# A change to a kernel

A Trainium2 kernel in raw Bass. Each change is traced through the code before it is run; then its result is given, and at the end why.

## The inputs

From the reference program:

~~~python
kernel_name = 'mk_xattn_ffn_d2_seqx_r4_0936c1'
~~~

The reference program's inputs, by name, type and shape:

~~~text
x: float32 [4, 512, 512]
ctx_2048: float32 [4, 1601, 512]
mask_BxS2_ik0: int32 [4, 1601]
L0_xattn_wq: float32 [512, 512]
L0_xattn_bq: float32 [512]
L0_xattn_wkv: float32 [1024, 512]
L0_xattn_bkv: float32 [1024]
L0_xattn_wp: float32 [512, 512]
L0_xattn_bp: float32 [512]
L0_ffn_W1: float32 [2048, 512]
L0_ffn_W2: float32 [512, 2048]
L1_xattn_Wq: float32 [512, 512]
L1_xattn_bq: float32 [512]
L1_xattn_Wk: float32 [512, 512]
L1_xattn_bk: float32 [512]
L1_xattn_Wv: float32 [512, 512]
L1_xattn_bv: float32 [512]
L1_xattn_Wo: float32 [512, 512]
L1_xattn_bo: float32 [512]
L1_xattn_ln_gamma: float32 [512]
L1_xattn_ln_beta: float32 [512]
L1_xattn_residual_scale: float32 []
L1_ffn_W_up: float32 [512, 512]
L1_ffn_W_down: float32 [512, 512]
L1_ffn_W_gate: float32 [8, 512]
L1_ffn_W_expert: float32 [512, 512]
~~~

## The kernel

This version passes the check below. Parts that the changes do not touch are left out, as marked.

~~~python
from contextlib import ExitStack
from itertools import chain
import concourse.bass as bass
from concourse import mybir
F32 = mybir.dt.float32
F32R = mybir.dt.float32r
BF16 = mybir.dt.bfloat16
I32 = mybir.dt.int32
ALU = mybir.AluOpType
ACT = mybir.ActivationFunctionType
AX = mybir.AxisListType
P = 128
B, S, D, T, H, FF, NE = 4, 512, 512, 1601, 16, 2048, 8
DH = D // H
KT = D // P
RT = S // P
HPG = P // DH
NG = H // HPG
UNITS = B * NG
TT = -(-T // P)
TP = T + T % 2
TROWS = [min(P, T - P * i) for i in range(TT)]
KCH = [(0, 402), (402, 400), (802, 400), (1202, 400)]
MCH, MW, MV = [0, 400, 800, 1200], 402, 401
FT = FF // P
MAGIC = 12582912.0
ROOT = float(DH) ** 0.5
# ... lines 28 to 42 left out
        self.sem, self.n = sem, 0
# ... lines 44 to 53 left out
class Norm:
    def __init__(self, sbuf, sem, tag):
# ... lines 56 to 60 left out
        self.var_ready, self.root_ready = sem(f"var_ready_{tag}"), sem(f"root_ready_{tag}")
def build(nc, a, out):
    with ExitStack() as stack:
        V, A, M, G, Y = nc.vector, nc.scalar, nc.tensor, nc.gpsimd, nc.sync
        psum = stack.enter_context(nc.psum_tensor("psum", [P, 8, 512], F32))
        bank = lambda i: psum[:, i, :]
# ... lines 67 to 78 left out
        k_hi = [scratch(f"k_hi{n}", (UNITS, P, TP)) for n in range(2)]
        k_lo = [scratch(f"k_lo{n}", (UNITS, P, TP)) for n in range(2)]
# ... lines 81 to 92 left out
            def sem(name):
                mine.append(scope.enter_context(nc.semaphore(name)))
                return mine[-1]
# ... lines 96 to 101 left out
        def load(dst, src, sem):
            dst, src = (x.bitcast(F32) if x.dtype == F32R else x for x in (dst, src))
            Y.dma_start(dst, src).then_inc(sem, 16)
# ... lines 105 to 113 left out
        def row_products(dst, columns):
            for r in range(RT):
                m = M.matmul(dst[:, r * P:(r + 1) * P], columns[:, r:r + 1].to_broadcast([P, P]), ident[:],
                             start=True, stop=True)
            return m
        def norm_on_dve(own, nm, rows, normed, turn, done):
            for k in range(RT):
                s = own.after(V.bn_stats(nm.stats[:, k, :], rows[:, k, :]))
            yield
            V.wait_ge(own.sem, s)
            for k in range(RT):
                s = own.after(V.bn_aggr(nm.mv[:, k, :], nm.stats[:, k, :]))
            V.wait_ge(own.sem, s)
            V.tensor_scalar(nm.ve[:], nm.mv[:, :, 1], EPS, None, ALU.add).then_inc(nm.var_ready, 1)
            yield
            yield
            V.wait_ge(nm.root_ready, turn + 1)
            s = own.after(V.tensor_tensor(nm.t[:], nm.r[:], nm.r[:], ALU.mult))
            V.wait_ge(own.sem, s)
            s = own.after(V.tensor_tensor(nm.t[:], nm.t[:], nm.ve[:], ALU.mult))
            V.wait_ge(own.sem, s)
            s = own.after(V.tensor_scalar(nm.t[:], nm.t[:], -0.5, 1.5, ALU.mult, ALU.add))
            V.wait_ge(own.sem, s)
            s = own.after(V.tensor_tensor(nm.r[:], nm.r[:], nm.t[:], ALU.mult))
            V.wait_ge(own.sem, s)
            for k in range(RT):
                last = V.tensor_scalar(normed[:, k, :], rows[:, k, :], nm.mv[:, k, 0:1], nm.r[:, k:k + 1],
# ... lines 141 to 147 left out
        def root_on_pool(nm, turn):
            G.wait_ge(nm.var_ready, turn + 1)
            G.tensor_tensor(nm.r[:], nm.ve[:], minus_half[:], ALU.pow).then_inc(nm.root_ready, 1)
        def quantise_on_dve(own, rows, scale, recip, done):
            s = own.after(V.tensor_reduce(scale[:], rows[:], AX.X, ALU.max, apply_absolute_value=True))
# ... lines 153 to 169 left out
        G.memset(ident[:], 0.0).then_inc(G_done, 1)
        G.wait_ge(G_done, 1)
        G.affine_select(out=ident[:], in_=ident[:], compare_op=ALU.not_equal, fill=1.0,
# ... lines 173 to 175 left out
        class SplitWeights:
            def __init__(self, sem, stage, tag):
                self.stage, self.tiles = stage, []
                self.landed = [sem(f"{tag}_landed{i}") for i in range(len(stage))]
# ... lines 180 to 189 left out
            def on_sp(self, j):
# ... lines 191 to 194 left out
                elif before >= 0:
                    Y.wait_ge(self.lo_dve, before // 2 + 1)
                load(self.stage[i][:, 0:w], src, self.landed[i])
            def on_act(self, j):
                _, hi, _, w = self.tiles[j]
                i = j % len(self.stage)
                A.wait_ge(self.landed[i], 16 * (j // len(self.stage)) + 16)
                A.activation(hi, self.stage[i][:, 0:w], ACT.Copy).then_inc(self.hi_done, 1)
# ... lines 203 to 208 left out
            def on_pool(self, j):
                _, hi, lo, w = self.tiles[j]
                if j % 2:
                    G.wait_ge(self.hi_done, j + 1)
                    G.tensor_tensor(lo, self.stage[j % len(self.stage)][:, 0:w], f32(hi),
# ... lines 214 to 220 left out
        def kv_and_q_projection(context, rows, next_k, next_q, win_max):
            with ExitStack() as scope:
# ... lines 223 to 227 left out
                spare = next_k[1][:].rearrange("p j t -> p (j t)")
                spare = [spare[:, i * KT * D:(i + 1) * KT * D].rearrange("p (k c) -> p k c", c=D) for i in range(3)]
                layer_0 = {"wk0_hi": spare[0], "wk0_lo": spare[1], "wv0_hi": spare[2], "wv0_lo": next_q[1][:]}
# ... lines 231 to 238 left out
                c_hi, c_lo = sbuf("ctx_hi", [P, KT, TP], F32R), sbuf("ctx_lo", [P, KT, TP], F32R)
                kt_hi = [sbuf(f"kt_hi{i}", [P, TP], F32R) for i in range(2)]
                kt_lo = [sbuf(f"kt_lo{i}", [P, TP], F32R) for i in range(2)]
                bk = [sbuf(f"bk{n}", [P, KT]) for n in range(2)]
                bv = [sbuf(f"bv{n}", [P, D]) for n in range(2)]
                nm = Norm(sbuf, sem, "q0")
# ... lines 245 to 253 left out
                ctx_hi_done, ctx_lo_done = sem("ctx_hi_done"), sem("ctx_lo_done")
                tile_done, k_hi_done, evicted = sem("tile_done"), sem("k_hi_done"), sem("evicted")
                k_stored = [sem(f"k_stored{i}") for i in range(2)]
                v_stored = [sem(f"v_stored{i}") for i in range(4)]
                rows_landed, normed, coded = sem("rows_landed"), sem("normed"), sem("coded")
                stepped_ps, stepped = sem("stepped_ps"), sem("stepped")
# ... lines 260 to 266 stand in the diff
                four = lambda ap: ap.rearrange("p (f c) -> p f c", c=P)
                halved = [(a["w1_t"][k * P:(k + 1) * P, c * D:(c + 1) * D],
                           *(d[NG * c:NG * (c + 1), :, k, :].rearrange("f p c -> p f c") for d in (w1_hi_d, w1_lo_d)))
                          for c in range(FF // D) for k in range(KT)]
# ... lines 271 to 282 stand in the diff
                    j, rest = divmod(i, RT * 2)
                    return j, rest // 2, rest % 2
                def query_ticks(b):
                    return 24 if b < B - 1 else 24 - EARLIER
# ... lines 287 to 294 left out
                def split_index(b, k, c):
                    return (b * KT + k) * len(KCH) + c
                def tile_index(b, n, inner):
                    return b * TILES + n * (TILES // 2) + inner
# ... lines 299 to 306 left out
                def pe_program():
                    def weight_turns():
                        for _ in range(LATE - 1):
# ... lines 310 to 318 left out
                    def maxima():
                        for _ in range(MAXIMA_AT):
                            yield
                        M.wait_ge(unit_0_landed, 16 * 6)
# ... lines 323 to 336 stand in the diff
                        slot, free = q_banks.take(("step", b))
                        if free:
                            M.wait_ge(*free)
                        M.wait_ge(coded, job(b) + 1)
# ... lines 341 to 351 left out
                        for g in range(NG):
# ... lines 353 to 358 left out
                            q_banks.freed_by(q_scaled, b * NG + g + 1)
# ... lines 360 to 376 left out
                    for b in range(B):
                        side = side_work(b, weight_turns, q_of, projection_weight)
                        more = maxima() if b == B - 1 else iter(())
                        first = []
                        for c in range(len(KCH)):
                            slot, free = kv_banks.take(tile_index(b, 0, c), among=kv_slots(b))
                            if free:
                                M.wait_ge(*free)
                            kv_banks.freed_by(evicted, tile_index(b, 0, c) + 1)
                            first.append(slot)
                        for k in range(KT):
                            if b == 0:
                                weights.wait_on_pe(k + 1)
                            for c, (c0, cw) in enumerate(KCH):
                                M.wait_ge(ctx_lo_done, split_index(b, k, c) + 1)
                                m = products(bank(first[c])[:, 0:cw], k_terms(0, 0, k, c0, cw),
                                             start=k == 0, stop=k == KT - 1)
                                if k == KT - 1:
                                    m.then_inc(tile_done, 1)
                        for n in range(2):
                            if b == 0:
                                weights.wait_on_pe((2 * n + 1) * KT)
                            for g in range(NG):
                                for c, (c0, cw) in enumerate(KCH):
                                    if n == g == 0:
                                        continue
                                    i = tile_index(b, n, g * len(KCH) + c)
# ... lines 404 to 409 left out
                                    products(bank(slot)[:, 0:cw], terms).then_inc(tile_done, 1)
                                    kv_banks.freed_by(evicted, i + 1)
                                    next(side, None)
                                    next(more, None)
# ... lines 414 to 416 left out
                            for t, height in enumerate(TROWS):
                                i = tile_index(b, n, NG * len(KCH) + t)
# ... lines 419 to 425 left out
                                products(bank(slot)[0:height, :], terms).then_inc(tile_done, 1)
                                kv_banks.freed_by(evicted, i + 1)
                                next(side, None)
                                next(more, None)
                        for _ in chain(side, more):
                            pass
                def act_program():
                    def weight_turns():
                        for _ in range(LATE - 1):
                            yield
                        for k in range(KT):
                            A.wait_ge(turned_ps, k + 1)
                            A.activation(wt[:, k, :], bank(q_banks.where["wq", k]), ACT.Copy).then_inc(turned, 1)
                            yield
                    def halves():
# ... lines 441 to 443 left out
                        for n in range(len(halved)):
                            yield
                            yield
                            A.wait_ge(h_landed, 16 * (n + 1))
                            if n:
                                A.wait_ge(h_stored, 32 * n)
# ... lines 450 to 455 stand in the diff
                        A.wait_ge(stepped_ps, b + 1)
                        if b == 0:
                            weights.wait_staged(A)
                        if b:
                            A.wait_ge(q_scaled, b * NG)
                        if b == WP - 1:
                            A.wait_ge(wp_stored, 32)
                        A.activation(step_row[:], bank(q_banks.where["step", b]), ACT.Copy).then_inc(stepped, 1)
# ... lines 464 to 466 left out
                        for k in range(KT):
                            A.wait_ge(turned_ps, KT * job(b) + k + 1)
                            A.activation(xq_t[:, k, :], bank(q_banks.where["turn", b, k]),
                                         ACT.Copy).then_inc(turned, 1)
                            yield
                    def projection_weight():
# ... lines 473 to 475 left out
                        for k in range(KT):
                            A.wait_ge(turned_ps, KT * WP + k + 1)
                            A.activation(xq_t[:, k, :], bank(q_banks.where["wp", k]), ACT.Copy).then_inc(turned, 1)
                            yield
                        A.wait_ge(q_scaled, (WP - 1) * NG)
                        A.wait_ge(w_row_ps, 1)
                        A.activation(step_row[:], bank(q_banks.where["w_row"]), ACT.Copy).then_inc(w_row_done, 1)
# ... lines 483 to 488 stand in the diff
                            if b == 0:
                                weights.on_act(k)
                            A.wait_ge(ctx_landed[k], 16 * b + 16)
                            for c0, cw in KCH:
                                end = min(c0 + cw, T)
                                A.activation(c_hi[:, k, c0:end], raw[k][:, c0:end], ACT.Copy).then_inc(ctx_hi_done, 1)
                        if b == 0:
                            A.wait_ge(biases, 16 * 5)
                        for n in range(2):
                            for g in range(NG):
# ... lines 499 to 501 left out
                                for c, (c0, cw) in enumerate(KCH):
                                    i = tile_index(b, n, g * len(KCH) + c)
                                    A.wait_ge(tile_done, i + 1)
# ... lines 505 to 510 stand in the diff
                                next(side, None)
                                next(beside, None)
                        for _ in side:
                            pass
                    for _ in beside:
                        pass
                def dve_program():
                    def weight_turns():
                        V.wait_ge(rows_landed, 16)
                        yield from quantise_on_dve(own, rows, w_step, w_recip, coded)
                        for _ in range(LATE - 5):
                            yield
                    def halves():
# ... lines 524 to 526 left out
                        for n in range(len(halved)):
# ... lines 528 to 531 left out
                            for _ in range(JOB_TICKS - 2):
                                yield
                    def q_of(b):
# ... lines 535 to 537 left out
                        yield from norm_on_dve(own, nm, rows, rows, b, normed)
# ... lines 539 to 541 left out
                        yield from quantise_on_dve(own, rows, step, recip, coded)
# ... lines 543 to 545 left out
                        for g in range(NG):
# ... lines 547 to 550 left out
                            V.scalar_tensor_tensor(out=full[:], in0=bank(q_banks.where["q", b, g]),
                                                   scalar=w_step[:, g:g + 1], in1=step_row[:],
                                                   op0=ALU.mult, op1=ALU.mult).then_inc(q_scaled, 1)
                            if u:
                                V.wait_ge(q_stored, 32 * u)
                            V.wait_ge(q_scaled, u + 1)
# ... lines 557 to 563 left out
                    def projection_weight():
                        V.wait_ge(rows_landed, 16 * (WP + 1))
                        yield from quantise_on_dve(own, rows, p_step, p_recip, coded)
                    def maxima():
                        for _ in range(MAXIMA_AT):
                            yield
# ... lines 570 to 578 stand in the diff
                    V.memset(f32(c_lo[:, :, T:TP]), 0.0).then_inc(padded, 1)
                    beside = halves()
                    for b in range(B):
                        side = side_work(b, weight_turns, q_of, projection_weight)
                        more = maxima() if b == B - 1 else iter(())
                        if b:
                            V.wait_ge(tile_done, b * TILES)
                        for k in range(KT):
                            if b == 0:
                                weights.on_dve(k)
                            for c, (c0, cw) in enumerate(KCH):
                                end = min(c0 + cw, T)
                                V.wait_ge(ctx_hi_done, split_index(b, k, c) + 1)
                                V.tensor_tensor(c_lo[:, k, c0:end], raw[k][:, c0:end], f32(c_hi[:, k, c0:end]),
                                                ALU.subtract).then_inc(ctx_lo_done, 1)
                        if b == 0:
                            V.wait_ge(biases, 16 * 5)
                        for n in range(2):
                            for g in range(NG):
# ... lines 598 to 600 left out
                                for c, (c0, cw) in enumerate(KCH):
                                    i = tile_index(b, n, g * len(KCH) + c)
# ... lines 603 to 607 left out
                                    if n or g:
                                        next(side, None)
                                        next(beside, None)
                                        next(more, None)
                            if b == n == 0:
                                weights.wait_staged(V)
                            for t, height in enumerate(TROWS):
                                i = tile_index(b, n, NG * len(KCH) + t)
                                v = v_index(b, n, t)
                                V.wait_ge(tile_done, i + 1)
# ... lines 618 to 623 left out
                                next(more, None)
                        for _ in chain(side, more):
                            pass
                    for _ in beside:
                        pass
                def pool_program():
                    for j in range(len(weights.tiles)):
# ... lines 631 to 644 stand in the diff
                            weights.on_sp(j)
                            yield
                        for _ in range(FIRST_JOB - len(weights.tiles) + len(weights.stage)):
                            yield
                        for n, (src, hi, lo) in enumerate(halved):
# ... lines 650 to 652 left out
                            for _ in range(JOB_TICKS - 1):
# ... lines 654 to 658 left out
                    def q_of(b):
                        if b == 0:
                            for _ in range(LATE + 6):
# ... lines 662 to 676 left out
                        if b == WP - 2:
                            for _ in range(12):
                                yield
                            Y.wait_ge(turned, KT * (WP + 1))
# ... lines 681 to 710 stand in the diff
                    load(bq[:], a["bq0"], biases)
                    for n in range(2):
                        load(bk[n][:], a[f"bk{n}"], biases)
# ... lines 714 to 718 left out
                    for b in range(B):
                        side = q_of(b)
                        more = next_units() if b == B - 1 else iter(())
                        next(side, None)
                        for n in range(2):
                            for g in range(NG):
                                u, s = k_turn(b, n, g), k_turn(b, n, g) % 2
                                for _ in range(len(KCH) - 1):
                                    next(side, None)
                                    next(more, None)
# ... lines 729 to 732 left out
                                Y.wait_ge(evicted, tile_index(b, n, g * len(KCH) + 3) + 1)
                                store(k_lo[n][b * NG + g], kt_lo[s][:], k_stored[s])
                                if b + 1 < B and n == 0:
                                    Y.wait_ge(ctx_lo_done, split_index(b, g, 3) + 1)
                                    load(raw[g][:], a["ctx_t"][b + 1][g * P:(g + 1) * P, :], ctx_landed[g])
                                next(side, None)
                                next(more, None)
                                if n or g:
                                    next(beside, None)
                            for t, height in enumerate(TROWS):
                                v = v_index(b, n, t)
                                Y.wait_ge(evicted, tile_index(b, n, NG * len(KCH) + t) + 1)
                                store(v_rows[n][b][t * P:t * P + height, :], v_out[v % 4][0:height, :], v_stored[v % 4])
                                next(side, None)
                                next(more, None)
                                next(beside, None)
                        for _ in chain(side, more):
                            pass
                    for _ in beside:
                        pass
# ... lines 753 to 759 left out
                    Y.wait_ge(unit_1_landed, 16 * 6)
# ... lines 761 to 766 left out
        def attention_0(next_k, next_q, win_max):
            NQ, NSLOT, NPROBS, LAG, CLOSE_AT, TURN_AT, WINDOWS = 3, 3, 8, 2, 4, 11, 3
            LAST_SUM = 1
            with ExitStack() as scope:
                sbuf = allocator(scope)
                sem, close = opened(scope)
                k_st = [*next_k, sbuf("k_st02", [P, HPG, TP], F32R)]
                q_st = [*next_q, sbuf("q_st02", [P, HPG, S], F32R)]
# ... lines 775 to 777 left out
                ones = sbuf("ones0", [P, DH])
# ... lines 779 to 784 left out
                set_up, rows_set = sem("set_up"), sem("rows_set")
# ... lines 786 to 791 left out
                max_ps, max_done, columns = sem("max_ps"), sem("max_done"), sem("columns")
                turned_ps, turned = sem("turned_ps"), sem("turned")
                score_banks, windows = Banks((0, 1, 7)), Banks((1, 2))
                window = lambda slot: psum[:, 2 * slot:2 * slot + 2, :]
# ... lines 796 to 822 left out
                def pe_program():
                    def max_of(u, i):
# ... lines 825 to 830 left out
                        for w in range(2):
                            start = MCH[2 * c + w]
                            m = M.matmul(window(slot)[:, w, 0:MW], q_st[s][0:96, j, r * P:(r + 1) * P],
                                         k_st[s][0:96, j, start:start + MW], start=True, stop=True)
                        m.then_inc(max_ps, 1)
                        windows.freed_by(max_done, max_window(u, i) + 1)
# ... lines 837 to 853 left out
                        m.then_inc(closed_ps, 1)
                        windows.freed_by(o_done, u + 1)
                    def scores(u, t, j):
                        s, rows = u % NSLOT, TROWS[t]
# ... lines 858 to 865 stand in the diff
                                 start=True, stop=True).then_inc(scored, 1)
                        score_banks.freed_by(exp_done, score(u, t, j) + 1)
                    def values(u, t):
                        rows, pr = TROWS[t], probs[tile(u, t) % NPROBS]
# ... lines 870 to 874 left out
                        for j in range(HPG):
                            m = M.matmul(acc[j * DH:(j + 1) * DH, :], v_st[u % 2][0:rows, t, j * DH:(j + 1) * DH],
# ... lines 877 to 888 left out
                        for j in range(HPG):
                            m = M.matmul(den[j * DH:(j + 1) * DH, :], ones[0:rows, :], pr[0:rows, j, :],
                                         start=(t == pooled_tiles(u)), stop=False)
                        m.then_inc(tile_read, 1)
                    def last_sum(u):
                        M.wait_ge(pool_added, adds(u + 1))
                        for j in range(HPG):
                            m = M.matmul(den[j * DH:(j + 1) * DH, :], ones[:], pooled[u % 2][:, j, :], start=False, stop=True)
# ... lines 897 to 924 left out
                def act_program():
# ... lines 926 to 937 left out
                    def copy_acc(u):
# ... lines 939 to 941 left out
                        A.activation(acc_sb[:], acc, ACT.Copy).then_inc(acc_copied, 1)
                    def copy_den(u):
                        A.wait_ge(summed, u + 1)
                        A.activation(den_sb[:], den, ACT.Copy).then_inc(den_copied, 1)
# ... lines 946 to 953 left out
                def dve_program():
                    def max_of(u, i):
                        j, r, c = window_of(i)
                        V.wait_ge(max_ps, max_window(u, i) + 1)
                        V.tensor_reduce(win_max[:, r, j, c:c + 1], window(windows.where["max", u, i])[:, :, 0:MV],
                                        AX.XY, ALU.max).then_inc(max_done, 1)
                    def turn(u):
                        if u:
                            V.wait_ge(max_done, max_window(u + 1, 0))
                        own.after(V.tensor_reduce(max_pair[:, :, :, 0], win_max[:], AX.X, ALU.max))
                        s = own.after(V.tensor_reduce(max_pair[:, :, :, 1].bitcast(F32R), win_max[:], AX.X, ALU.max,
                                                      negate=True))
                        V.tensor_reduce(max_cols[:, :, 96:104:2], win_max[:], AX.X, ALU.max,
                                        negate=True).then_inc(columns, 1)
                        V.wait_ge(own.sem, s)
                        V.tensor_reduce(max_cols[:, :, 97:104:2], max_pair[:], AX.X, ALU.add,
                                        negate=True).then_inc(columns, 1)
                    def spread(u):
                        V.wait_ge(turned_ps, u + 1)
                        for j in range(0, HPG, 2):
                            V.tensor_copy(q_st[u % NSLOT][96:128, j:j + 2, :],
                                          window(windows.where["turn", u])[96:128, 0:1, :].to_broadcast([DH, 2, S])
                                          ).then_inc(turned, 1)
                    def closing(u):
# ... lines 978 to 981 left out
                        s = own.after(V.reciprocal(rec[:], ps[:, 1, 0:S:DH].rearrange("p (r j) -> p r j", j=HPG)))
# ... lines 983 to 985 left out
                        V.tensor_tensor(o_sb[:].rearrange("p r (j d) -> p (r j) d", d=DH),
                                        ps[:, 0, :].rearrange("p (n d) -> p n d", d=DH),
                                        rec[:].rearrange("p r j -> p (r j)").unsqueeze(2).to_broadcast([P, RT * HPG, DH]),
# ... lines 989 to 1005 left out
                def pool_program():
                    for u in range(UNITS):
                        for k in range(1, pooled_tiles(u)):
                            G.wait_ge(exp_done, score(u, k, HPG))
                            if k == 1:
                                if u >= 2:
                                    G.wait_ge(summed, u - 1)
                                before = probs[tile(u, 0) % NPROBS]
                            else:
                                G.wait_ge(pool_added, adds(u) + k - 1)
                                before = pooled[u % 2]
                            G.tensor_tensor(pooled[u % 2][:], before[:], probs[tile(u, k) % NPROBS][:],
                                            ALU.add).then_inc(pool_added, 1)
                def sp_program():
                    def load_kq(u):
                        s = u % NSLOT
                        for quarter in range(NQ):
                            rows = slice(quarter * DH, (quarter + 1) * DH)
                            load(k_st[s][rows, :, :], (k_hi, k_lo, k_hi)[quarter][0][u].rearrange("(j d) t -> d j t", d=DH),
                                 kq_landed[s])
                            load(q_st[s][rows, :, :], (q_hi, q_hi, q_lo)[quarter][0][u].rearrange("(j d) t -> d j t", d=DH),
# ... lines 1027 to 1030 left out
                             v_landed[u % 2])
                        load(v_st[u % 2][0:TROWS[-1], TT - 1, :], v_src[(TT - 1) * P:T, :], v_landed[u % 2])
                    def store_o(u):
                        Y.wait_ge(o_done, u + 1)
# ... lines 1035 to 1041 stand in the diff
                                Y.wait_ge(scored, score(u, 0, 0))
                            load_kq(u + 2)
                        if u:
                            if u + 1 < UNITS:
# ... lines 1046 to 1056 left out
        def ffn_0_and_q_projection_1(early_k, x_hi, x_lo, v_view, mask_i, bound):
            with ExitStack() as scope:
                sbuf = allocator(scope)
                sem, close = opened(scope)
                NW2, IN_KEYS = 4, HPG * TP // D
# ... lines 1062 to 1078 left out
                nm, nq = Norm(sbuf, sem, "f0"), Norm(sbuf, sem, "q1")
# ... lines 1080 to 1102 left out
                def pe_program():
# ... lines 1104 to 1186 left out
                    for _ in projected(0):
                        pass
                    operand(0)
                    for b in range(B):
                        sides = [projected(b + 1) if b + 1 < B else iter(()), queries(b - 1) if b else iter(())]
                        first_half(b, 0)
                        for f in range(FT):
# ... lines 1194 to 1197 left out
                            else:
                                for _ in chain(*sides):
                                    pass
# ... lines 1201 to 1205 left out
                    for _ in queries(B - 1):
                        pass
                def act_program():
                    def projected(b):
                        for _ in range(8):
                            yield
                        for k in range(KT):
# ... lines 1213 to 1215 left out
                            A.activation(oq_t[:, k, :], bank(hidden.where["q", b, k]), ACT.Copy).then_inc(q_turned, 1)
                            yield
                    def operand(b):
                        if b:
                            A.wait_ge(hidden_ps, b * FT)
                        for k in range(KT):
                            A.wait_ge(x_ps, b * KT + k + 1)
                            A.activation(x_hi[:, k, :], bank(hidden.where["x", b, k]),
                                         ACT.Copy).then_inc(x_hi_done, 1)
                    def queries(b):
# ... lines 1226 to 1229 left out
                        for k in range(KT):
                            A.wait_ge(xq_ps, b * KT + k + 1)
                            A.activation(xq_hi[:, k, :], bank(hidden.where["xq", b, k]),
                                         ACT.Copy).then_inc(xq_hi_done, 1)
# ... lines 1234 to 1245 left out
                    def gelu(b, f):
# ... lines 1247 to 1250 left out
                        A.activation(g_hi[f % 2][:], code[f % 2][:], ACT.Copy).then_inc(g_hi_done, 1)
                    for _ in projected(0):
                        pass
                    operand(0)
                    A.wait_ge(q_tables, 16 * 4)
                    for b in range(B):
                        sides = [projected(b + 1) if b + 1 < B else iter(()), queries(b - 1) if b else iter(())]
                        gelu(b, 0)
                        for f in range(FT):
# ... lines 1260 to 1263 left out
                            else:
                                for _ in chain(*sides):
                                    pass
# ... lines 1267 to 1270 left out
                    for _ in queries(B - 1):
                        pass
                def dve_program():
                    def projected(b):
# ... lines 1275 to 1277 left out
                        yield from quantise_on_dve(own, cols, step, recip, o_coded)
# ... lines 1279 to 1299 left out
                        yield from norm_on_dve(own, nm, now, cols, b, normed)
# ... lines 1301 to 1305 left out
                    def queries(b):
# ... lines 1307 to 1309 left out
                        yield from norm_on_dve(own, nq, rows[b % 2], xn, b, xn_done)
# ... lines 1311 to 1339 left out
                    for _ in projected(0):
                        pass
# ... lines 1342 to 1346 left out
                    for b in range(B):
                        sides = [projected(b + 1) if b + 1 < B else iter(()), queries(b - 1) if b else iter(())]
                        first_half(b, 0)
                        for f in range(FT):
# ... lines 1351 to 1354 left out
                            else:
                                for _ in chain(*sides):
                                    pass
# ... lines 1358 to 1365 left out
                    for _ in queries(B - 1):
                        pass
                def pool_program():
                    root_on_pool(nm, 0)
                    for b in range(B):
                        if b:
                            root_on_pool(nq, b - 1)
                        if b + 1 < B:
                            root_on_pool(nm, b + 1)
                    root_on_pool(nq, B - 1)
                def sp_program():
# ... lines 1377 to 1424 left out
                    for quarter in range(4):
                        part = slice(quarter * DH, (quarter + 1) * DH)
                        load(early_k[0][part, :, :], (k_hi, k_lo)[quarter % 2][1][0].rearrange("(j d) t -> d j t", d=DH),
# ... lines 1428 to 1450 left out
        def attention_1(early_k, early_q, early_v, bound):
# ... lines 1452 to 1455 left out
            with ExitStack() as scope:
                sbuf = allocator(scope)
                sem, close = opened(scope)
                k_st = [*early_k, *(sbuf(f"k_st{n}{s}", [P, HPG, TP], F32R) for s in range(2, NG))]
# ... lines 1460 to 1579 left out
                def act_program():
# ... lines 1581 to 1585 left out
                    def copy_out(u):
# ... lines 1587 to 1589 left out
                        A.activation(acc_sb[:], acc, ACT.Copy).then_inc(acc_copied, 1)
                        A.activation(den_sb[:], den, ACT.Copy).then_inc(den_copied, 1)
# ... lines 1592 to 1641 left out
                def pool_program():
                    for u in range(UNITS):
                        for k in range(1, len(POOLED)):
                            t = POOLED[k]
                            this = probs[tile(u, t) % NPROBS]
                            G.wait_ge(exp_done, score(u, t, HALVES))
                            if k == 1:
                                if u:
                                    G.wait_ge(summed, u)
                                before = probs[tile(u, POOLED[0]) % NPROBS]
                            else:
                                G.wait_ge(pool_added, adds(u) + k - 1)
                                before = pooled
                            G.tensor_tensor(pooled[:], before[:], this[:], ALU.add).then_inc(pool_added, 1)
# ... lines 1656 to 1690 left out
        def out_projection_and_ffn_1():
            with ExitStack() as scope:
# ... lines 1693 to 1705 left out
                nm = Norm(sbuf, sem, "f1")
# ... lines 1707 to 1810 left out
                def act_program():
                    def projected(b):
# ... lines 1813 to 1816 left out
                        for g in range(NG):
                            A.activation(o_hi[:, g, :], o_cols[:, g, :], ACT.Copy).then_inc(o_hi_done, 1)
                            if g % 2:
                                yield
                    def operand(b):
                        if b:
                            A.wait_ge(ex_ps, b * RT)
                        for k in range(KT):
                            A.wait_ge(x_ps, b * KT + k + 1)
                            A.activation(x_hi[:, k, :], bank(banks.where["x", b, k]),
                                         ACT.Copy).then_inc(x_hi_done, 1)
# ... lines 1828 to 1837 left out
                    for b in range(B):
# ... lines 1839 to 1843 left out
                        for r in range(RT):
                            A.activation(residual[:, r, :], rows[:, r, :], ACT.Copy).then_inc(copied, 1)
# ... lines 1846 to 1849 left out
                        A.activation(logits_t[:], bank(banks.where["g", b]), ACT.Copy).then_inc(g_copied, 1)
# ... lines 1851 to 1966 left out
                def pool_program():
                    def projected(b):
                        G.wait_ge(x_landed, 16 * (b + 1))
                        for r in range(RT):
                            G.tensor_tensor(rows[:, r, :], rows[:, r, :], beta[:], ALU.add).then_inc(beta_added, 1)
# ... lines 1972 to 1975 left out
                    G.wait_ge(rows_given, 64)
# ... lines 1977 to 2012 left out
        with ExitStack() as scope:
# ... lines 2014 to 2016 left out
            next_k = [k_0, sbuf("k_st01", [P, HPG, TP], F32R)]
            next_q = [q_0, sbuf("q_st01", [P, HPG, S], F32R)]
            win_max = sbuf("win_max", [P, RT, HPG, 2])
# ... lines 2020 to 2064 left out
~~~

## The check

Each version is built for the chip and then run in the instruction-level simulator with its race detector on. The run must end, and the outputs must be finite and agree with the reference within bounds. A version can fail by a data race, a semaphore race, a deadlock, NaN or inf, wrong values, a read of memory that it has not written, or a refusal by the build. The simulator fills memory that was never written with NaN and refuses most reads of bytes that still belong to an earlier tile.

## Change 1, to the kernel above

~~~diff
--- before.py
+++ after.py
@@ -260,7 +260,7 @@
                 turned_ps, turned = sem("turned_ps"), sem("turned")
                 w_row_ps, w_row_done, wp_stored = sem("w_row_ps"), sem("w_row_done"), sem("wp_stored")
                 p_step, p_recip = sbuf("wp0_scale", [P, KT]), sbuf("wp0_recip", [P, KT])
-                FIRST_JOB, JOB_TICKS, LATE = 12, 5, 10
+                FIRST_JOB, JOB_TICKS, LATE = 12, 4, 10
                 h_hi = sbuf("h_hi", [P, D], F32R)
                 h_raw, h_lo = same_place(sbuf, ("h_raw", [P, D]), ("h_lo", [P, D], F32R))
                 h_landed, h_hi_done, h_lo_done, h_stored = sem("h_landed"), sem("h_hi_done"), sem("h_lo_done"), sem("h_stored")
@@ -271,12 +271,13 @@
                 halved += [(a["w2_t"][f * P:(f + 1) * P, :], w2_hi_d[f], w2_lo_d[f]) for f in range(FT)]
                 halved += [(a["wq1_t"][k * P:(k + 1) * P, :], wq_hi_d[k], wq_lo_d[k]) for k in range(KT)]
                 q_done, q_scaled, q_split, q_stored = sem("q_done"), sem("q_scaled"), sem("q_split"), sem("q_stored")
-                picked, pick_set = sem("picked"), sem("pick_set")
+                picked = sem("picked")
                 unit_0_landed, unit_1_landed = sem("unit_0_landed"), sem("unit_1_landed")
                 max_ps, max_done = sem("max_ps"), sem("max_done")
                 pick = sbuf("pick", [P, HPG])
                 kv_banks, q_banks = Banks(range(6)), Banks((6, 7))
-                MAXIMA_AT, EARLIER = 22, 12
+                MAXIMA_AT, ONE_WINDOW, EARLIER = 25, 10, 6
+                first_bank = lambda i: 4 + 2 * (i % 2 if i >= ONE_WINDOW else 0)
                 def kv_slots(b):
                     return range(6) if b < B - 1 else range(4)
                 def window_of(i):
@@ -323,14 +324,19 @@
                         M.wait_ge(evicted, (B - 1) * TILES)
                         for i in range(HPG * RT * 2):
                             j, r, c = window_of(i)
-                            if i:
+                            if 0 < i < ONE_WINDOW:
                                 M.wait_ge(max_done, i)
+                            elif i > ONE_WINDOW:
+                                M.wait_ge(max_done, i - 1)
+                            if i == ONE_WINDOW + 1:
+                                M.wait_ge(q_scaled, B * NG)
                             for w in range(2):
                                 start = MCH[2 * c + w]
-                                m = M.matmul(psum[:, 4 + w, 0:MW], next_q[0][0:96, j, r * P:(r + 1) * P],
+                                m = M.matmul(psum[:, first_bank(i) + w, 0:MW], next_q[0][0:96, j, r * P:(r + 1) * P],
                                              next_k[0][0:96, j, start:start + MW], start=True, stop=True)
                             m.then_inc(max_ps, 1)
-                            yield
+                            if i % 8 < 7:
+                                yield
                     def q_of(b):
                         for _ in range(query_ticks(b) if b else 24 - 3):
                             yield
@@ -450,6 +456,14 @@
                             A.activation(h_hi[:], h_raw[:], ACT.Copy).then_inc(h_hi_done, 1)
                             for _ in range(JOB_TICKS - 2):
                                 yield
+                    def picks():
+                        yield
+                        yield
+                        A.wait_ge(picked, 1)
+                        A.wait_ge(ctx_lo_done, split_index(B, 0, 0))
+                        for j in range(HPG):
+                            A.activation(next_k[0][96:128, j, :], pick[96:128, j:j + 1].to_broadcast([DH, TP]), ACT.Copy)
+                            yield
                     def q_of(b):
                         for _ in range(query_ticks(b) if b else 24 - 3):
                             yield
@@ -483,6 +497,7 @@
                     beside = halves()
                     for b in range(B):
                         side = side_work(b, weight_turns, q_of, projection_weight)
+                        more = picks() if b == B - 1 else iter(())
                         if b:
                             A.wait_ge(tile_done, b * TILES)
                         for k in range(KT):
@@ -505,6 +520,7 @@
                                     A.activation(kt_hi[s][:, c0:c0 + cw], bank(kv_banks.where[i])[:, 0:cw],
                                                  ACT.Identity, bias=bk[n][:, g:g + 1]).then_inc(k_hi_done, 1)
                                     if n or g:
+                                        next(more, None)
                                         next(side, None)
                                         next(beside, None)
                             for t in range(TT):
@@ -570,9 +586,10 @@
                         for i in range(HPG * RT * 2):
                             j, r, c = window_of(i)
                             V.wait_ge(max_ps, i + 1)
-                            V.tensor_reduce(win_max[:, r, j, c:c + 1], psum[:, 4:6, 0:MV], AX.XY,
-                                            ALU.max).then_inc(max_done, 1)
-                            yield
+                            V.tensor_reduce(win_max[:, r, j, c:c + 1], psum[:, first_bank(i):first_bank(i) + 2, 0:MV],
+                                            AX.XY, ALU.max).then_inc(max_done, 1)
+                            if i % 8 < 7:
+                                yield
                     V.tensor_reduce(pick[96:128, :], ident[96:128, 96:104].rearrange("p (j two) -> p j two", two=2),
                                     AX.X, ALU.add).then_inc(picked, 1)
                     V.memset(f32(c_hi[:, :, T:TP]), 0.0).then_inc(padded, 1)
@@ -631,14 +648,6 @@
                         weights.on_pool(j)
                     for b in range(B):
                         root_on_pool(nm, b)
-                    picks = pick[96:128, :].unsqueeze(2).to_broadcast([DH, HPG, TP])
-                    G.wait_ge(picked, 1)
-                    G.wait_ge(nm.root_ready, B)
-                    G.wait_ge(ctx_lo_done, split_index(B, 0, 0))
-                    G.tensor_copy(next_k[0][96:128, :, :], picks).then_inc(pick_set, 1)
-                    G.wait_ge(pick_set, 1)
-                    G.wait_ge(tile_done, tile_index(B - 1, 1, 0))
-                    G.tensor_copy(next_k[1][96:128, :, :], picks).then_inc(pick_set, 1)
                 def sp_program():
                     def halves():
                         for j in range(len(weights.stage), len(weights.tiles)):
@@ -681,30 +690,32 @@
                             store(wp_t_d, xq_t[:], wp_stored)
                             Y.wait_ge(w_row_done, 1)
                             store(wp_row_d, step_row[:], wp_stored)
-                    def load_unit(u, landed):
+                    def load_keys(u, landed):
                         for quarter in range(3):
                             part = slice(quarter * DH, (quarter + 1) * DH)
                             load(next_k[u][part, :, :], (k_hi, k_lo, k_hi)[quarter][0][u].rearrange("(j d) t -> d j t", d=DH),
                                  landed)
-                        yield
+                            for _ in range(4):
+                                yield
+                    def load_queries(u, landed):
                         for quarter in range(3):
                             part = slice(quarter * DH, (quarter + 1) * DH)
                             load(next_q[u][part, :, :], (q_hi, q_hi, q_lo)[quarter][0][u].rearrange("(j d) t -> d j t", d=DH),
                                  landed)
                     def next_units():
-                        yield
+                        for _ in range(4):
+                            yield
                         Y.wait_ge(ctx_lo_done, split_index(B, 0, 0))
-                        unit = load_unit(0, unit_0_landed)
-                        next(unit, None)
-                        for _ in range(19):
+                        yield from load_keys(0, unit_0_landed)
+                        for _ in range(26 - 4 - 12):
                             yield
                         Y.wait_ge(turned_ps, KT * (job(B - 1) + 1))
-                        next(unit, None)
-                        for _ in range(12):
+                        load_queries(0, unit_0_landed)
+                        for _ in range(8):
                             yield
                         Y.wait_ge(tile_done, tile_index(B - 1, 1, 0))
-                        for _ in load_unit(1, unit_1_landed):
-                            pass
+                        yield from load_keys(1, unit_1_landed)
+                        load_queries(1, unit_1_landed)
                     for k in range(KT):
                         weights.on_sp(k)
                         load(raw[k][:], a["ctx_t"][0][k * P:(k + 1) * P, :], ctx_landed[k])
@@ -858,8 +869,8 @@
                         slot, free = score_banks.take(("score", u, t, j), among=(0, 1, 7) if three_banks(u, t) else (0, 1))
                         if free:
                             M.wait_ge(*free)
-                        if u == 2 and t == j == 0:
-                            M.wait_ge(rows_set, 16)
+                        if u == 1 and t == j == 0:
+                            M.wait_ge(rows_set, 32)
                         if t == 0 and j % 2 == 0:
                             M.wait_ge(turned, 2 * u + j // 2 + 1)
                         M.matmul(bank(slot)[0:rows, :], k_st[s][:, j, t * P:t * P + rows], q_st[s][:, j, :],
@@ -1035,7 +1046,8 @@
                         store(rows_of(o_rows_0, u // NG)[:, :, (u % NG) * P:(u % NG + 1) * P], o_sb[:], o_stored)
                     load_v(0)
                     load_v(1)
-                    load(k_st[2][96:128, :, :], k_st[0][96:128, :, :], rows_set)
+                    for s in (1, 2):
+                        load(k_st[s][96:128, :, :], k_st[0][96:128, :, :], rows_set)
                     for u in range(UNITS):
                         if u + 2 < UNITS:
                             if u + 2 >= NSLOT:
~~~

### Trace

1. The diff, in its order.
   - `JOB_TICKS` 5 to 4: the pace of `halves()` on SP, ACT and DVE.
   - `pick_set` goes. `MAXIMA_AT` 22 to 25, `EARLIER` 12 to 6, new `ONE_WINDOW = 10` and `first_bank(i)`, over PSUM banks 4 to 7.
   - PE maxima: new `max_done` waits, one `q_scaled` wait, output bank `first_bank(i) + w`, two windows in one tick after every eighth.
   - ACT: new `picks()` writes `next_k[0][96:128, j, :]`; it is stepped in the K evictions.
   - DVE maxima: reads `first_bank(i)` and the bank after it, same skipped yields.
   - Pool: both copies into `next_k[0]` and `next_k[1]` rows 96 to 127 go, with their waits on `picked`, `root_ready`, `ctx_lo_done`, `pick_set` and `tile_done`.
   - SP: `load_unit` becomes `load_keys` and `load_queries`, spread over ticks.
   - attention_0: `rows_set` wait becomes 32 at u = 1; SP loads rows 96 to 127 of `k_st[1]` and `k_st[2]`.

2. `JOB_TICKS`. ACT yields twice and then `JOB_TICKS - 2` = 2 more per job; SP and DVE use the same constant. Handoffs are by `h_landed`, `h_hi_done`, `h_lo_done` and `h_stored`, counted per job, and ACT, DVE and SP each drain `beside` at the end. A shorter period changes pace only as far as the printed lines show; part of `halves()` is left out.

3. ACT `picks()`. `A.wait_ge(picked, 1)` orders the read of `pick`, which DVE writes with `.then_inc(picked, 1)`. `split_index(B, 0, 0)` = 4 * 4 * 4 = 64, the total of `ctx_lo_done`, which was the Pool's guard too. Does ACT wait on work behind it? DVE's 64th subtraction needs only ACT's `ctx_hi_done`, issued earlier in the same b. No cycle. Shapes: input `[32, 1]` broadcast to `[32, 1602]`, output `[32, 1602]` at partition 96, both in SBUF, legal on ACT.

4. Is the missing increment on that activation a fault? The maxima read rows `0:96` only, and SP's loads fill rows 0 to 95. The next reader of rows 96 to 127 is attention_0, in another scope; the scope's `close` is left out. ACT evictions with `k_hi_done` follow on the same engine, and ScalarE's queue is strict FIFO. Nothing printed convicts this.

5. `next_k[1]` rows 96 to 127. Their writer is now `for s in (1, 2): load(k_st[s][96:128, :, :], k_st[0][96:128, :, :], rows_set)`. Two DMAs give 16 each; PE waits for 32, the full total, so no partial fill can satisfy it. The first reader of all 128 rows of `k_st[1]` is `scores(1, 0, 0)`, where the wait stands; u = 2 comes later on the same queue. This closes.

6. SP loads. Unit 0: 3 key plus 3 query DMAs give 96, matching `M.wait_ge(unit_0_landed, 16 * 6)`. Ticks on SP: n = 0 holds 4 * 4 + 13 = 29. After `next_units` yields 4, then 12, then 10, the queries go out at SP tick 26, a V tile of n = 0. PE counts 12 + 13 = 25 ticks in n = 0 because `n == g == 0` is skipped, so SP tick 26 corresponds to PE tick 22. PE blocks for unit 0 only at tick 25, so the load is reached first. `turned_ps` for the last job begins at PE tick 24 - 6 + 1 = 19 and is due over the next few ticks. Unit 1 waits for `tile_done` of n = 0, then loads 96 in all; `chain(side, more)` drains the rest. No cycle is seen.

7. PE maxima banks, by hand. `first_bank(i)` is 4 for i = 0 to 9. For i = 10, `10 % 2` is 0, so 4. For i = 11 it is 6, for 12 it is 4, and for 31 it is 6. A window covers two banks: 4 and 5, or 6 and 7. `kv_slots(3)` is `range(4)`, so K and V tiles stay off banks 4 and 5, and the wait `evicted, (B - 1) * TILES` clears earlier users.

8. PE waits, by hand. i = 1 to 9: `if 0 < i < ONE_WINDOW` waits `max_done >= i`, so window i - 1 has been reduced. i = 11: `elif i > ONE_WINDOW` waits 10; i = 12 waits 11, so windows 0 to 10 are read before bank 4 is reused; i = 31 waits 30, which covers window 29 in the same banks. i = 10: `0 < 10 < 10` is false, and `10 > 10` is false. There is no wait at all.

9. Does window 10 land on a fresh bank? By step 7 it goes to banks 4 and 5, the banks of window 9. PE's last wait is the one before window 9, `max_done >= 9`, which covers windows 0 to 8. DVE's read of window 9, `psum[:, 4:6, 0:MV]`, is signalled by `max_done` reaching 10, which PE does not await before it issues window 10 with `start=True` over the same columns.

10. Can another wait between them order it? Tick numbers: window 0 at tick 25, window 6 at 31, windows 7 and 8 at 32 (no yield after 7), 9 at 33, 10 at 34. Between 9 and 10 PE runs one K tile of n = 1. With four slots, its slot wait is expected on the eviction of the tile about four earlier, near tick 30. On DVE, window 9's reduction follows the eviction of tick 33 in program order, so the eviction of tick 30 implies only that windows through about 4 are done. That does not reach window 9.

11. Could the q side supply the order? `q_banks.freed_by(q_scaled, ...)` makes a later q product wait on an older DVE operation. To help, that operation would have to sit on DVE behind the reduction of window 9, and PE would have to wait for it at tick 34. DVE runs `side` before `more` in its early ticks, and the two-bank rotation looks back two products. Some yields of `q_of` are left out, so this is not excluded by text, but nothing printed gives it. `M.wait_ge(q_scaled, B * NG)` comes at i = 11, after the write.

12. The consequence. Window 9's reader waits for `max_ps >= 10`, signalled by window 9's own last matmul, so DVE starts about when PE has moved on. PE has one K tile to run before window 10. DVE reduces two PSUM banks of 401 columns each, and must first evict its own tile. The Trainium skill's PSUM page states that a TensorE write and a VectorE read in one bank and quadrant at once raise `PSUM_COLLISION`; the race detector needs only the missing order.

13. Banks 6 and 7 at i = 11. The q readers on DVE are closed by `q_scaled >= 16`; ACT's reads of turns and of the step precede those scalings by data dependence. Whether PE's last q product precedes tick 35 depends on left-out yields; no hang is shown.

14. Weighing. The copied pick rows, the `rows_set` count and the SP reshaping close or stay undecided. The hole at i = 10 is met in every run: PE rewrites banks 4 and 5 with no ordering against DVE's read of window 9. The forecast is a data race in PSUM; only an order in left-out q lines could remove it.

Verdict before the run: it fails with a data race (chance of passing: 8 in 100).

### Result

The version failed with a data race.

~~~text
PsumBankConflict: PSUM bank conflict (core 0): DVE READ(psum) and the earlier PE WRITE(psum) both use PSUM bank 4, partitions 0-31, and nothing orders them: the earlier instruction is PE instruction #2757 and engine DVE is only synchronized with PE instructions through #2744.
Prior Instruction I-3192 :  PE Matmult out=[dt.float32@psum_set+2048:[[4096, 128], [1, 402]]] in=[dt.float32r@k_st00_set+1602:[[6408, 96], [1, 402]], dt.float32r@q_st00_set+640:[[2048, 96], [1, 128]]] start_tensor_calc=True stop_tensor_calc=True tile_size=(128, 128) tile_position=(0, 0) 
Current Instruction I-5196 : DVE TensorReduce wait:S[max_ps]>=10 out=[dt.float32@win_max_set+3:[[32, 128], [1, 1]]] in=[dt.float32@psum_set+2048:[[4096, 128], [512, 2], [1, 401]]] op=AluOpType.max axis=AxisListType.XY  update:S[max_done]++1
~~~

## Trying a fix

Steps 8 and 9 found this fault. PE #2757, I-3192, is window 10: q offset 640 gives j = r = 1 and k offset 1602 gives start 0. DVE's I-5196 is window 9, `max_ps` 10, `win_max` offset 3. PE must wait for `max_done` 10 first.

~~~diff
--- before.py
+++ after.py
@@ -325,5 +325,5 @@
                         for i in range(HPG * RT * 2):
                             j, r, c = window_of(i)
-                            if 0 < i < ONE_WINDOW:
+                            if 0 < i <= ONE_WINDOW:
                                 M.wait_ge(max_done, i)
                             elif i > ONE_WINDOW:
~~~

Window 10 now waits for `max_done` 10, so window 9 is read before banks 4 and 5 are rewritten. Window 12 waits for 11 and covers window 10. DVE's reduction of window 9 needs only earlier PE work, so no cycle is seen. What stays open is the first use of banks 6 and 7 at i = 11, and the hand-over of ACT's pick rows through the left-out `close`. Both look likely to hold. Chance of passing: 85 in 100.

The patched version passed the check.

The run confirms the placement: with `max_done` 10 awaited before window 10, the check passes; the patched version was not run on a chip. The patch cures the fault and gives up no part of the change. The forecast's "needs only earlier PE work" is false: ahead of that reduction DVE also passes waits on others, such as `V.wait_ge(q_stored, 32 * u)` on SP's stores. Its view of `close` rested on left-out lines.

## Why change 1 failed

The deciding rule is the window reuse in the code: a window may be rewritten only after `max_done` covers the last window in the same banks. The original kernel was protected by `if i: M.wait_ge(max_done, i)`, which stood before every window but the first, all of them in banks 4 and 5.

A chip is exposed too: the Trainium skill's PSUM page says that an overlapping TensorE write and VectorE read raise `PSUM_COLLISION` and that the reader mostly gets wrong data. A write landing first would replace window 9's products. How often the timings overlap on a chip was not run.

The trace in hindsight. Steps 7 to 9 decided it and hold.

Step 3 is false in "needs only ACT's `ctx_hi_done`": in b = 3 DVE also passes `V.wait_ge(tile_done, b * TILES)`. ACT has the same wait earlier, so no cycle follows.

Recounted and holding: `split_index` 64, SP tick 26 against PE tick 22, window 10 at tick 34, 96 for each unit, 32 for `rows_set`.

Step 11 rested on left-out q lines; the first result shows that they give no order. Step 4 left the scope's `close` unseen and step 13 left yields unseen; the patched version keeps those lines, so neither fails this check.

To carry over. When one buffer window becomes two at a switch index, evaluate the reuse wait at exactly that index: the first window after the switch may still take the bank of the window just before it.
